# Moving the operand-difference and low-part subtractions of the projection phase from GpSimd to VectorE

A Trainium2 kernel in raw Bass, reviewed for correctness before it was run.

## The reference

~~~python
import numpy as np
import jax
import jax.numpy as jnp
def _softmax(x, axis=-1):
    return jax.nn.softmax(x, axis=axis)
def _gelu(x):
    return jax.nn.gelu(x, approximate=True)
def _silu(x):
    return jax.nn.silu(x)
def _sigmoid(x):
    return jax.nn.sigmoid(x)
def _layernorm(x, axis=-1, eps=1e-5):
    m = jnp.mean(x, axis=axis, keepdims=True)
    v = jnp.var(x, axis=axis, keepdims=True)
    return (x - m) / jnp.sqrt(v + eps)
def _scatter_add(tgt, idx, src, axis=0):
    return tgt.at[idx].add(src)
def _segment_sum(src, seg, n):
    return jax.ops.segment_sum(src, seg, n)
kernel_name = 'mk_adj_resnorm_d1_adj_512_8852c8'
def setup_inputs(seed: int = 0):
    np.random.seed(seed)
    _w = jnp.asarray
    def _rec_inputs():
        import jax
        import jax.numpy as jnp
        _gk = jax.random.key(seed)
        x = -0.000929 + 1 * jax.random.normal(jax.random.fold_in(_gk, 1), (8, 2048, 512), jnp.float32)
        _a = jax.random.bernoulli(jax.random.fold_in(_gk, 2), 0.0078125, (2048, 2048))
        adj = _a.astype(jnp.int32)
        return x, adj
    x, adj = _rec_inputs()
    def _L0_gnn_setup():
        import jax, jax.numpy as jnp
        import numpy as np
        B, K, DIN, DOUT = (32, 64, 512, 512)
        key = jax.random.key(seed)
        k1, k2, k3, k4 = jax.random.split(key, 4)
        x = jax.random.normal(k1, (B, K, DIN), dtype=jnp.float32)
        adj = jax.random.randint(k2, (K, K), 0, 2, dtype=jnp.int32)
        W = jax.random.normal(k3, (DOUT, 2 * DIN), dtype=jnp.float32) * 0.02
        b = jax.random.normal(k4, (DOUT,), dtype=jnp.float32) * 0.02
        return {'x': x, 'adj': adj, 'W': W, 'b': b}
    _L0_gnn_all = _L0_gnn_setup()
    _L0_gnn_in = {k: v for k, v in _L0_gnn_all.items() if k in ('W', 'b', )}
    del _L0_gnn_all
    return {
        "x": x,
        "adj": adj,
        "L0_gnn_W": _L0_gnn_in["W"],
        "L0_gnn_b": _L0_gnn_in["b"],
    }
def reference(x, adj, L0_gnn_W, L0_gnn_b):
    import jax
    import jax.numpy as jnp
    def _L0_gnn_ref(x, adj, W, b):
        import jax, jax.numpy as jnp
        import numpy as np
        B, K, DIN, DOUT = (32, 64, 512, 512)
        Din = x.shape[-1]
        Wi, Wj = (W[:, :Din], W[:, Din:])
        mi = jnp.einsum('bkd,od->bko', x, Wi)
        mj = jnp.einsum('bkd,od->bko', x, Wj)
        a = adj.astype(x.dtype)
        deg = a.sum(axis=1)
        out = deg[None, :, None] * (mi + b) + jnp.einsum('ij,bjo->bio', a, mj)
        return out
    x = _layernorm(x + _L0_gnn_ref(x, adj, L0_gnn_W, L0_gnn_b), axis=-1)
    return x
_drawn_inputs = setup_inputs
def setup_inputs(seed=0):
    import zlib
    import numpy as np
    out = dict(_drawn_inputs(seed))
    spreads = {}
    factors = {}
    for name, (base, spread) in spreads.items():
        noise = np.random.default_rng([zlib.crc32(name.encode()), seed]).standard_normal(out[name].shape)
        drawn = base * np.exp(spread * noise) if base else spread * noise
        out[name] = jnp.asarray(drawn.astype(out[name].dtype))
    for name, factor in factors.items():
        out[name] = (out[name] * factor).astype(out[name].dtype)
    return out
~~~

## The kernel before

This version passed the check below.

~~~python
import concourse.bass as bass
from concourse import mybir
from contextlib import ExitStack
def bass_adj_resnorm(nc, x, xt, adjt, wt, b, out):
    fp32 = mybir.dt.float32
    fp32r = mybir.dt.float32r
    bf16 = mybir.dt.bfloat16
    i32 = mybir.dt.int32
    u32 = mybir.dt.uint32
    i8 = mybir.dt.int8
    ALU = mybir.AluOpType
    ACT = mybir.ActivationFunctionType
    AX = mybir.AxisListType
    NB, N, D = x.shape
    DO = wt.shape[2]
    P = 128
    NT = N // P
    DK = D // P
    IB = N // DO
    TPB = DO // P
    GT = 4
    AB = 4
    NG = NT // GT
    NP = NT // 2
    TILES = NB * NT
    WARM_UP = 28
    NATIVE = 2
    LN = 7
    EPS = 1e-5
    HI_BITS = 0xFFFFF000
    S = 4096.0
    x_tiles = x.rearrange("b (t p) d -> (b t) p d", p=P)
    out_tiles = out.rearrange("b (t p) d -> (b t) p d", p=P)
    ctx = ExitStack()
    with ctx:
        def sb(name, shape, dt):
            return ctx.enter_context(nc.sbuf_tensor(name, shape, dt))
        def pb(name):
            return ctx.enter_context(nc.psum_tensor(name, [P, 512], fp32))
        def sem(name):
            return ctx.enter_context(nc.semaphore(name))
        mi_dram = nc.dram_tensor("mi_dram", [TILES, P, DO], fp32, kind="Internal").ap()
        adjT8 = sb("adjT8", [P, NT, N], i8)
        adjT = [sb(f"adjT{s}", [P, NT, P], fp32r) for s in range(2)]
        mj_hi = sb("mj_hi", [P, NT, DO], fp32r)
        mj_lo = sb("mj_lo", [P, NT, DO], fp32r)
        W_hi = sb("W_hi", [P, 2 * DK, DO], fp32r)
        W_lo = sb("W_lo", [P, 2 * DK, DO], fp32r)
        W_df = sb("W_df", [P, 2 * DK, DO], fp32r)
        x_raw = [sb(f"x_raw{s}", [P, D], fp32) for s in range(2)]
        x_top = sb("x_top", [P, D], fp32)
        x_hi = [sb(f"x_hi{s}", [P, D], fp32r) for s in range(2)]
        x_lo = [sb(f"x_lo{s}", [P, D], fp32r) for s in range(2)]
        x_df = [sb(f"x_df{s}", [P, D], fp32r) for s in range(2)]
        cross = [sb(f"cross{h}", [P, DO], fp32) for h in range(2)]
        mj = sb("mj", [P, DO], fp32)
        mi = sb("mi", [P, DO], fp32)
        mi_in = [sb(f"mi_in{s}", [P, DO], fp32) for s in range(2)]
        r = [sb(f"r{s}", [P, D], fp32) for s in range(GT)]
        adj_in = [sb(f"adj_in{s}", [P, DO], i32) for s in range(AB)]
        deg_part = [sb(f"deg_part{s}", [P, DO], fp32r) for s in range(2)]
        bias = sb("bias", [P, DO], fp32)
        deg = sb("deg", [P, NT], fp32)
        ones = sb("ones", [P, 2], fp32r)
        warm = sb("warm", [P, P], bf16)
        stats = sb("stats", [P, 6], fp32)
        mean_var = sb("mean_var", [P, 2], fp32)
        var_eps = sb("var_eps", [P, 1], fp32)
        std = sb("std", [P, 1], fp32)
        inv0 = sb("inv0", [P, 1], fp32)
        newton = sb("newton", [P, 2], fp32)
        inv_std = sb("inv_std", [P, 1], fp32)
        main_ps = [pb(f"main_ps{h}") for h in range(2)]
        cross_ps = [pb(f"cross_ps{h}") for h in range(2)]
        agg_ps = [pb(f"agg_ps{s}") for s in range(2)]
        deg_ps = pb("deg_ps")
        w_stage = [r[0], r[1], r[2], r[3], mi_in[0], mi_in[1], x_top, mi]
        scratch = [adjT8[:, 2 * q:2 * q + 2, N // 2:N].bitcast(fp32) for q in range(NT // 2)]
        w_top = scratch
        x_first = [adj_in[2][:, :].bitcast(fp32), adj_in[3][:, :].bitcast(fp32)]
        def halves(ap):
            return ap.rearrange("p (a d) -> p a d", a=2)
        w_loaded = [sem(f"w_loaded{c}") for c in range(2 * DK)]
        w_top_ready = sem("w_top_ready")
        w_hi_ready = sem("w_hi_ready")
        w_lo_ready = sem("w_lo_ready")
        w_ready = sem("w_ready")
        x_first_loaded = [sem(f"x_first_loaded{s}") for s in range(NATIVE)]
        b_loaded = sem("b_loaded")
        x_loaded = [sem(f"x_loaded{s}") for s in range(2)]
        x_top_ready = sem("x_top_ready")
        x_rest_ready = sem("x_rest_ready")
        x_parts_ready = sem("x_parts_ready")
        x_df_ready = sem("x_df_ready")
        cross_done = sem("cross_done")
        cross_ready = sem("cross_ready")
        main_done = sem("main_done")
        mj_ready = sem("mj_ready")
        mj_hi_ready = sem("mj_hi_ready")
        mj_lo_ready = sem("mj_lo_ready")
        mi_ready = sem("mi_ready")
        mi_stored = sem("mi_stored")
        mi_loaded = [sem(f"mi_loaded{s}") for s in range(2)]
        r_loaded = [sem(f"r_loaded{s}") for s in range(GT)]
        adj_loaded = [sem(f"adj_loaded{s}") for s in range(AB)]
        adj_cast = sem("adj_cast")
        deg_part_ready = sem("deg_part_ready")
        deg_in_psum = sem("deg_in_psum")
        deg_ready = sem("deg_ready")
        adjT_ready = sem("adjT_ready")
        zeroed = sem("zeroed")
        mib_ready = sem("mib_ready")
        res_ready = sem("res_ready")
        agg_done = sem("agg_done")
        sum_ready = sem("sum_ready")
        ln_step = sem("ln_step")
        std_ready = sem("std_ready")
        norm_ready = sem("norm_ready")
        out_stored = [sem(f"out_stored{s}") for s in range(GT)]
        block = ctx.enter_context(nc.Block())
        CHUNKS = IB * NT
        PROJ_CHUNKS = [0, 0, 2, 2, 2, 2, 2, 2, 2, 2, 2, 2, 2, 2, 2, 2]
        AGG_CHUNKS = [4, 3, 3, 3, 3, 4, 4, 4, 4, 4, 0, 0, 0, 0, 0, 0]
        def proj_chunks(t):
            first = sum(PROJ_CHUNKS[:t])
            return range(first, first + PROJ_CHUNKS[t])
        def agg_chunks(i):
            first = sum(PROJ_CHUNKS) + sum(AGG_CHUNKS[:i])
            return range(first, first + AGG_CHUNKS[i])
        def over_batches(eng, batch):
            batch(0)
            with eng.Fori(1, NB - 1) as bt:
                batch(bt)
            batch(NB - 1)
        def over_groups(eng, zero, final, group):
            if zero:
                for g in range(NG):
                    group(g)
            elif final:
                with eng.Fori(0, NG - 1) as g:
                    group(g)
                group(NG - 1)
            else:
                with eng.Fori(0, NG) as g:
                    group(g)
        def known(*v):
            return all(isinstance(a, int) for a in v)
        @block.sync
        def _(sp):
            def load_chunk(c):
                if c >= AB:
                    sp.wait_ge(adj_cast, c - AB + 1)
                    sp.wait_ge(deg_part_ready, c - AB + 1)
                sp.dma_start(adj_in[c % AB][:, :], adjt[c // NT, c % NT]).then_inc(adj_loaded[c % AB], 16)
            def store_mi(n):
                sp.wait_ge(mi_ready, n + 1)
                sp.dma_start(mi_dram[n], mi[:, :]).then_inc(mi_stored, 16)
            sp.dma_start(x_first[0], xt[0]).then_inc(x_first_loaded[0], 16)
            for c in range(DK, 2 * DK):
                sp.dma_start(w_stage[c][:, :], wt[c]).then_inc(w_loaded[c], 16)
            sp.dma_start(x_first[1], xt[1]).then_inc(x_first_loaded[1], 16)
            for c in range(DK):
                sp.dma_start(w_stage[c][:, :], wt[c]).then_inc(w_loaded[c], 16)
            for s in range(2):
                sp.dma_start(x_raw[s][:, :], xt[NATIVE + s]).then_inc(x_loaded[s], 16)
            sp.dma_start(bias[:, :], b.partition_broadcast(P)).then_inc(b_loaded, 16)
            for c in range(2):
                load_chunk(c)
            for n in range(NATIVE):
                sp.wait_ge(main_done, NATIVE + n + 1)
                load_chunk(2 + n)
                store_mi(n)
            def load_mi(m, u):
                sp.dma_start(mi_in[u % 2][:, :], mi_dram[m]).then_inc(mi_loaded[u % 2], 16)
            def load_r(m, u):
                sp.dma_start(r[u][:, :], x_tiles[m]).then_inc(r_loaded[u], 16)
            def batch(bt):
                zero = known(bt) and bt == 0
                base = NT * bt
                def proj(g):
                    for u in range(GT):
                        if zero and GT * g + u < NATIVE:
                            continue
                        if zero:
                            for c in proj_chunks(GT * g + u):
                                load_chunk(c + AB)
                        store_mi(base + GT * g + u)
                over_groups(sp, zero, False, proj)
                sp.wait_ge(mi_stored, 16 * (base + 2))
                for u in range(2):
                    load_mi(base + u, u)
                for u in range(GT - 1):
                    if not zero:
                        sp.wait_ge(out_stored[u], 16 * NG * bt)
                    load_r(base + u, u)
                def agg(g):
                    for u in range(GT):
                        i = GT * g + u
                        m = base + i
                        begin = known(g) and g == 0
                        ending = known(g) and g == NG - 1
                        if begin and u == 0:
                            sp.wait_ge(mi_stored, 16 * (base + NT))
                        if not (ending and u >= GT - 2):
                            sp.wait_ge(res_ready, m + 1)
                            load_mi(m + 2, u)
                        if not (ending and u >= 1):
                            if not (zero and begin and u == 0):
                                sp.wait_ge(out_stored[(u + 3) % GT], 16 * (NG * bt + g + (u + 3) // GT))
                            load_r(m + 3, (u + 3) % GT)
                        if zero:
                            for c in agg_chunks(i):
                                if c + AB < CHUNKS:
                                    load_chunk(c + AB)
                        sp.wait_ge(norm_ready, m + 1)
                        sp.dma_start(out_tiles[m], r[u][:, :]).then_inc(out_stored[u], 16)
                agg(0)
                if zero:
                    for g in range(1, NG - 1):
                        agg(g)
                else:
                    with sp.Fori(1, NG - 1) as g:
                        agg(g)
                agg(NG - 1)
            over_batches(sp, batch)
            for u in range(GT):
                sp.wait_ge(out_stored[u], 16 * NG * NB)
        @block.gpsimd
        def _(pool):
            pool.memset(warm[:, :], 0.0).then_inc(zeroed, 1)
            pool.memset(ones[:, :].bitcast(fp32), 1.0).then_inc(zeroed, 1)
            def difference(n, s):
                pool.wait_ge(x_parts_ready, 2 * (n - NATIVE) + 2)
                pool.tensor_tensor(x_df[s][:, :], x_top[:, :], x_lo[s][:, :].bitcast(fp32),
                                   ALU.subtract).then_inc(x_df_ready, 1)
            def rest_of_mj(n, t):
                pool.wait_ge(mj_hi_ready, n + 1)
                pool.tensor_tensor(mj_lo[:, bass.ds(t, 1), :].rearrange("p t d -> p (t d)"), mj[:, :],
                                   mj_hi[:, bass.ds(t, 1), :].rearrange("p t d -> p (t d)").bitcast(fp32),
                                   ALU.subtract).then_inc(mj_lo_ready, 1)
            def add_bias(m, u, turn):
                pool.wait_ge(mi_loaded[u % 2], turn)
                pool.tensor_tensor(mi_in[u % 2][:, :], mi_in[u % 2][:, :], bias[:, :], ALU.add).then_inc(mib_ready, 1)
            difference(NATIVE, 0)
            def batch(bt):
                zero = known(bt) and bt == 0
                final = known(bt) and bt == NB - 1
                def proj(g):
                    for u in range(GT):
                        if zero and GT * g + u < NATIVE:
                            continue
                        n = NT * bt + GT * g + u
                        if not (final and known(g) and g == NG - 1 and u == GT - 1):
                            difference(n + 1, (u + 1) % 2)
                        rest_of_mj(n, GT * g + u)
                over_groups(pool, zero, final, proj)
                if zero:
                    pool.wait_ge(b_loaded, 16)
                with pool.Fori(0, NP) as k:
                    for u in range(2):
                        add_bias(NT * bt + 2 * k + u, u, 16 * (NP * bt + k + 1))
            over_batches(pool, batch)
        @block.tensor
        def _(pe):
            def project_native(n, h):
                into = main_ps[h] if n == 0 else cross_ps[h]
                if h == 0:
                    pe.wait_ge(x_first_loaded[n], 16)
                for k in range(DK):
                    c = (1 - h) * DK + k
                    if n == 0:
                        pe.wait_ge(w_loaded[c], 16)
                    last = nc.tensor.matmul(into[:, :], x_first[n][:, k * P:(k + 1) * P], w_stage[c][:, :],
                                            start=(k == 0), stop=(k == DK - 1))
                last.then_inc(main_done, 1)
            def project(n, s, h, first):
                half = 1 - h
                if first:
                    pe.wait_ge(w_ready, (h + 1) * DK)
                if h == 0:
                    pe.wait_ge(x_df_ready, n - NATIVE + 1)
                if first:
                    pe.wait_ge(mj_ready if h == 0 else mi_ready, NATIVE)
                else:
                    pe.wait_ge(cross_ready, 2 * (n - NATIVE) - 1 + h)
                for k in range(DK):
                    last = nc.tensor.matmul(cross_ps[h][:, :], x_df[s][:, k * P:(k + 1) * P],
                                            W_df[:, half * DK + k, :], start=(k == 0), stop=(k == DK - 1))
                last.then_inc(cross_done, 1)
                if first:
                    pe.wait_ge(w_hi_ready, (h + 1) * DK)
                    pe.wait_ge(w_lo_ready, (h + 1) * DK)
                pe.wait_ge(mj_ready if h == 0 else mi_ready, n)
                for k in range(DK):
                    nc.tensor.matmul(main_ps[h][:, :], x_hi[s][:, k * P:(k + 1) * P],
                                     W_hi[:, half * DK + k, :], start=(k == 0), stop=False)
                    last = nc.tensor.matmul(main_ps[h][:, :], x_lo[s][:, k * P:(k + 1) * P],
                                            W_lo[:, half * DK + k, :], start=False, stop=(k == DK - 1))
                last.then_inc(main_done, 1)
            def degrees(q):
                pe.wait_ge(deg_part_ready, NT * (q + 1))
                for t in range(TPB):
                    last = nc.tensor.matmul(deg_ps[:, 2 * t:2 * t + 2], deg_part[q % 2][:, t * P:(t + 1) * P], ones[:, :],
                                            start=True, stop=True)
                last.then_inc(deg_in_psum, 1)
            def aggregate(bt, i, s, first, wait_free):
                m = NT * bt + i
                if wait_free:
                    pe.wait_ge(sum_ready, m - 1)
                pe.wait_ge(adjT_ready, m + 1)
                if first:
                    pe.wait_ge(mj_lo_ready, NT * bt + NT - 1 - NATIVE)
                for j in range(NT):
                    if first and j == NT - 1:
                        pe.wait_ge(mj_lo_ready, NT * bt + NT - NATIVE)
                    for part in (mj_hi, mj_lo):
                        last = nc.tensor.matmul(agg_ps[s][:, :], adjT[s][:, j, :], part[:, j, :],
                                                start=(j == 0 and part is mj_hi),
                                                stop=(j == NT - 1 and part is mj_lo))
                last.then_inc(agg_done, 1)
            def batch(bt):
                zero = known(bt) and bt == 0
                final = known(bt) and bt == NB - 1
                def proj(g):
                    for u in range(GT):
                        if zero and GT * g + u < NATIVE:
                            continue
                        n = NT * bt + GT * g + u
                        for h in range(2):
                            project(n, u % 2, h, zero and GT * g + u == NATIVE)
                            if zero and g == 2 and u == 3 and h == 0:
                                degrees(0)
                over_groups(pe, zero, False, proj)
                if zero:
                    for i in range(NT):
                        if i == 2:
                            degrees(1)
                        if i == 7:
                            degrees(2)
                        if i == 11:
                            degrees(3)
                        aggregate(0, i, i % 2, i == 0, i >= 2)
                else:
                    for i in range(2):
                        aggregate(bt, i, i, i == 0, True)
                    with pe.Fori(1, NP) as k:
                        for i in range(2):
                            aggregate(bt, 2 * k + i, i, False, True)
            pe.wait_ge(zeroed, 2)
            with pe.Fori(0, WARM_UP // 4) as _:
                for _ in range(4):
                    nc.tensor.matmul(agg_ps[0][:, 0:P], warm[:, :], warm[:, :], start=True, stop=True)
            for h in range(2):
                for n in range(NATIVE):
                    project_native(n, h)
            over_batches(pe, batch)
        @block.scalar
        def _(act):
            def copy_w_hi(c, order):
                act.wait_ge(w_top_ready, order + 1)
                nc.scalar.activation(halves(W_hi[:, c, :]), w_top[order], ACT.Copy).then_inc(w_hi_ready, 1)
            def native_mj_hi(n):
                act.wait_ge(main_done, n + 1)
                nc.scalar.activation(mj_hi[:, n, :], (main_ps if n == 0 else cross_ps)[0][:, :],
                                     ACT.Copy).then_inc(mj_hi_ready, 1)
            def native_mi(n):
                act.wait_ge(main_done, NATIVE + n + 1)
                if n:
                    act.wait_ge(mi_stored, 16 * n)
                nc.scalar.activation(mi[:, :], (main_ps if n == 0 else cross_ps)[1][:, :],
                                     ACT.Copy).then_inc(mi_ready, 1)
            def parts(n, s):
                act.wait_ge(x_top_ready, n - NATIVE + 1)
                if not (known(n) and n < NATIVE + 2):
                    act.wait_ge(main_done, 2 * n - 2)
                nc.scalar.activation(x_hi[s][:, :], x_top[:, :], ACT.Copy).then_inc(x_parts_ready, 1)
                act.wait_ge(x_rest_ready, n - NATIVE + 1)
                nc.scalar.activation(x_lo[s][:, :], x_raw[s][:, :], ACT.Copy, scale=S).then_inc(x_parts_ready, 1)
            def load_x(n, s):
                act.wait_ge(x_parts_ready, 2 * (n - NATIVE) - 2)
                act.dma_start(x_raw[s][:, :], xt[n]).then_inc(x_loaded[s], 16)
            def take_cross(n, h):
                act.wait_ge(cross_done, 2 * (n - NATIVE) + 1 + h)
                act.wait_ge(mj_ready if h == 0 else mi_ready, n)
                nc.scalar.activation(cross[h][:, :], cross_ps[h][:, :], ACT.Copy).then_inc(cross_ready, 1)
            def top_of_mj(n, t):
                act.wait_ge(mj_ready, n + 1)
                nc.scalar.activation(mj_hi[:, bass.ds(t, 1), :].rearrange("p t d -> p (t d)"), mj[:, :],
                                     ACT.Copy).then_inc(mj_hi_ready, 1)
            def cast_chunk(c):
                s = c % AB
                act.wait_ge(adj_loaded[s], 16 * (c // AB + 1))
                q, j = c // NT, c % NT
                nc.scalar.activation(adjT8[:, j, q * DO:(q + 1) * DO], adj_in[s][:, :], ACT.Copy).then_inc(adj_cast, 1)
            def widen(i, s, chunks):
                if chunks is not None:
                    act.wait_ge(adj_cast, chunks)
                nc.scalar.activation(adjT[s][:, :, :], adjT8[:, :, bass.ds(i * P, P)], ACT.Copy).then_inc(adjT_ready, 1)
            def root(m):
                act.wait_ge(ln_step, LN * m + 3)
                nc.scalar.activation(std[:, :], var_eps[:, :], ACT.Sqrt).then_inc(std_ready, 1)
            for order in range(DK):
                copy_w_hi(DK + order, order)
            native_mj_hi(0)
            copy_w_hi(0, DK)
            native_mj_hi(1)
            parts(NATIVE, 0)
            load_x(NATIVE + 2, 0)
            native_mi(0)
            for order in range(1, DK):
                copy_w_hi(order, DK + order)
            native_mi(1)
            def batch(bt):
                zero = known(bt) and bt == 0
                final = known(bt) and bt == NB - 1
                def proj(g):
                    last_group = known(g) and g == NG - 1
                    for u in range(GT):
                        t = GT * g + u
                        n = NT * bt + t
                        if zero and t < NATIVE:
                            continue
                        if not (final and last_group and u == GT - 1):
                            parts(n + 1, (u + 1) % 2)
                        take_cross(n, 0)
                        if not (final and last_group and u >= GT - 3):
                            load_x(n + 3, (u + 1) % 2)
                        if zero:
                            for c in proj_chunks(t)[:-1]:
                                cast_chunk(c)
                        take_cross(n, 1)
                        top_of_mj(n, t)
                        if zero:
                            cast_chunk(proj_chunks(t)[-1])
                        if last_group and u in (0, 2):
                            widen(u // 2, u // 2, NT if zero else None)
                over_groups(act, zero, True, proj)
                if zero:
                    for i in range(NT):
                        for c in agg_chunks(i):
                            cast_chunk(c)
                        if i < NT - 2:
                            act.wait_ge(agg_done, i + 1)
                            widen(i + 2, i % 2, NT * ((i + 2) // TPB + 1))
                        root(i)
                else:
                    with act.Fori(0, NP - 1) as k:
                        for i in range(2):
                            m = NT * bt + 2 * k + i
                            act.wait_ge(agg_done, m + 1)
                            widen(2 * k + i + 2, i, None)
                            root(m)
                    for i in range(2):
                        root(NT * bt + NT - 2 + i)
            over_batches(act, batch)
        @block.vector
        def _(dve):
            def split_w(c, order):
                top = w_top[order]
                dve.wait_ge(w_loaded[c], 16)
                nc.vector.tensor_scalar(top.bitcast(u32), halves(w_stage[c][:, :]).bitcast(u32),
                                        HI_BITS, None, ALU.bitwise_and).then_inc(w_top_ready, 1)
                dve.wait_ge(w_top_ready, order + 1)
                nc.vector.tensor_tensor(halves(W_lo[:, c, :]), halves(w_stage[c][:, :]), top,
                                        ALU.subtract).then_inc(w_lo_ready, 1)
                dve.wait_ge(w_lo_ready, order + 1)
                nc.vector.scalar_tensor_tensor(halves(W_df[:, c, :]), top, 1.0 / S,
                                               halves(W_lo[:, c, :]).bitcast(fp32),
                                               ALU.mult, ALU.subtract).then_inc(w_ready, 1)
            def native_mj_lo(n):
                dve.wait_ge(main_done, n + 1)
                dve.wait_ge(mj_hi_ready, n + 1)
                nc.vector.tensor_tensor(mj_lo[:, n, :], (main_ps if n == 0 else cross_ps)[0][:, :],
                                        mj_hi[:, n, :].bitcast(fp32), ALU.subtract).then_inc(mj_ready, 1)
            def split_x(n, s, turn):
                dve.wait_ge(x_loaded[s], turn)
                if not (known(n) and n == NATIVE):
                    dve.wait_ge(x_parts_ready, 2 * (n - NATIVE))
                    dve.wait_ge(x_df_ready, n - NATIVE)
                nc.vector.tensor_scalar(x_top[:, :].bitcast(u32), x_raw[s][:, :].bitcast(u32),
                                        HI_BITS, None, ALU.bitwise_and).then_inc(x_top_ready, 1)
                dve.wait_ge(x_top_ready, n - NATIVE + 1)
                nc.vector.tensor_tensor(x_raw[s][:, :], x_raw[s][:, :], x_top[:, :],
                                        ALU.subtract).then_inc(x_rest_ready, 1)
            def combine_mj(n):
                dve.wait_ge(main_done, 2 * n + 1)
                dve.wait_ge(cross_ready, 2 * (n - NATIVE) + 1)
                if not (known(n) and n == NATIVE):
                    dve.wait_ge(mj_lo_ready, n - NATIVE)
                nc.vector.scalar_tensor_tensor(mj[:, :], main_ps[0][:, :], 1.0 + 1.0 / S, cross[0][:, :],
                                               ALU.mult, ALU.subtract).then_inc(mj_ready, 1)
            def combine_mi(n):
                dve.wait_ge(main_done, 2 * n + 2)
                dve.wait_ge(cross_ready, 2 * (n - NATIVE) + 2)
                dve.wait_ge(mi_stored, 16 * n)
                nc.vector.scalar_tensor_tensor(mi[:, :], main_ps[1][:, :], 1.0 + 1.0 / S, cross[1][:, :],
                                               ALU.mult, ALU.subtract).then_inc(mi_ready, 1)
            def count_chunk(c):
                s = c % AB
                dve.wait_ge(adj_loaded[s], 16 * (c // AB + 1))
                q = c // NT
                part = deg_part[q % 2]
                if c % NT == 0:
                    if q >= 2:
                        dve.wait_ge(deg_in_psum, q - 1)
                    nc.vector.tensor_copy(part[:, :], adj_in[s][:, :]).then_inc(deg_part_ready, 1)
                else:
                    dve.wait_ge(deg_part_ready, c)
                    nc.vector.tensor_tensor(part[:, :], part[:, :].bitcast(fp32), adj_in[s][:, :],
                                            ALU.add).then_inc(deg_part_ready, 1)
            def take_degrees(q):
                dve.wait_ge(deg_in_psum, q + 1)
                nc.vector.tensor_copy(deg[:, q * TPB:(q + 1) * TPB],
                                      deg_ps[:, 0:2 * TPB].rearrange("p (t c) -> p t c", c=2)[:, :, 0]
                                      ).then_inc(deg_ready, 1)
            def residual(m, i, u, turn):
                dve.wait_ge(mib_ready, m + 1)
                dve.wait_ge(r_loaded[u], turn)
                if known(m) and m < NT:
                    dve.wait_ge(deg_ready, m // TPB + 1)
                nc.vector.scalar_tensor_tensor(r[u][:, :], mi_in[u % 2][:, :], deg[:, bass.ds(i, 1)], r[u][:, :],
                                               ALU.mult, ALU.add).then_inc(res_ready, 1)
            def normalise(m, u, s):
                dve.wait_ge(res_ready, m + 1)
                dve.wait_ge(agg_done, m + 1)
                nc.vector.tensor_tensor(r[u][:, :], agg_ps[s][:, :], r[u][:, :], ALU.add).then_inc(sum_ready, 1)
                dve.drain()
                nc.vector.bn_stats(stats[:, :], r[u][:, :]).then_inc(ln_step, 1)
                dve.drain()
                nc.vector.bn_aggr(mean_var[:, :], stats[:, :]).then_inc(ln_step, 1)
                dve.wait_ge(ln_step, LN * m + 2)
                nc.vector.tensor_scalar_add(var_eps[:, :], mean_var[:, 1:2], EPS).then_inc(ln_step, 1)
                dve.wait_ge(std_ready, m + 1)
                nc.vector.reciprocal(inv0[:, :], std[:, :]).then_inc(ln_step, 1)
                dve.wait_ge(ln_step, LN * m + 4)
                nc.vector.scalar_tensor_tensor(newton[:, 0:1], inv0[:, :], var_eps[:, :], inv0[:, :],
                                               ALU.mult, ALU.mult).then_inc(ln_step, 1)
                dve.wait_ge(ln_step, LN * m + 5)
                nc.vector.tensor_scalar(newton[:, 1:2], newton[:, 0:1], -0.5, 1.5,
                                        ALU.mult, ALU.add).then_inc(ln_step, 1)
                dve.wait_ge(ln_step, LN * m + 6)
                nc.vector.tensor_tensor(inv_std[:, :], inv0[:, :], newton[:, 1:2], ALU.mult).then_inc(ln_step, 1)
                dve.wait_ge(ln_step, LN * m + 7)
                nc.vector.tensor_scalar(r[u][:, :], r[u][:, :], mean_var[:, 0:1], inv_std[:, :],
                                        ALU.subtract, ALU.mult).then_inc(norm_ready, 1)
            for order in range(DK):
                split_w(DK + order, order)
            native_mj_lo(0)
            split_w(0, DK)
            native_mj_lo(1)
            split_x(NATIVE, 0, 16)
            for order in range(1, DK):
                split_w(order, DK + order)
            split_x(NATIVE + 1, 1, 16)
            def batch(bt):
                zero = known(bt) and bt == 0
                final = known(bt) and bt == NB - 1
                def proj(g):
                    for u in range(GT):
                        t = GT * g + u
                        n = NT * bt + t
                        if zero and t < NATIVE:
                            continue
                        combine_mj(n)
                        if not (final and known(g) and g == NG - 1 and u >= GT - 2):
                            split_x(n + 2, u % 2, 16 * (NP * bt + 2 * g + u // 2 + 1))
                        if zero:
                            for c in proj_chunks(t)[:-1]:
                                count_chunk(c)
                        combine_mi(n)
                        if zero:
                            count_chunk(proj_chunks(t)[-1])
                        if zero and g == 3 and u == 1:
                            take_degrees(0)
                over_groups(dve, zero, final, proj)
                base = NT * bt
                residual(base, 0, 0, 16 * (NG * bt + 1))
                def agg(g):
                    for u in range(GT):
                        i = GT * g + u
                        m = base + i
                        if zero:
                            for c in agg_chunks(i):
                                count_chunk(c)
                            if i == 2:
                                take_degrees(1)
                            if i == 7:
                                take_degrees(2)
                            if i == 11:
                                take_degrees(3)
                        ending = known(g) and g == NG - 1 and u == GT - 1
                        if not ending:
                            residual(m + 1, i + 1, (u + 1) % GT, 16 * (NG * bt + g + 1 + (u + 1) // GT))
                        normalise(m, u, u % 2)
                if zero:
                    for g in range(NG):
                        agg(g)
                else:
                    with dve.Fori(0, NG - 1) as g:
                        agg(g)
                    agg(NG - 1)
            over_batches(dve, batch)
def kernel(**inputs):
    import numpy as _np
    import concourse.bacc as _bacc
    from concourse import mybir as _mybir
    from concourse.bass_utils import run_bass_kernel_spmd as _run
    x = _np.asarray(inputs["x"])
    adj = _np.asarray(inputs["adj"])
    w = _np.asarray(inputs["L0_gnn_W"])
    nb, n, d = x.shape
    do = w.shape[0]
    p = 128
    laid = {
        "x": x,
        "xt": x.reshape(nb * n // p, p, d // p, p).transpose(0, 3, 2, 1).reshape(nb * n // p, p, d),
        "adjt": adj.reshape(n // do, do, n // p, p).transpose(0, 2, 3, 1),
        "wt": w.reshape(do, 2 * d // p, p).transpose(1, 2, 0),
        "b": _np.asarray(inputs["L0_gnn_b"]),
    }
    nc = _bacc.Bacc("TRN2", target_bir_lowering=False, num_devices=1, dynamic_dma_scratch_size=4096)
    arrays, args = {}, []
    for name in ("x", "xt", "adjt", "wt", "b"):
        a = _np.ascontiguousarray(laid[name])
        arrays[f"in_{name}"] = a
        args.append(nc.dram_tensor(f"in_{name}", a.shape, _mybir.dt.from_np(a.dtype), kind="ExternalInput").ap())
    args.append(nc.dram_tensor("out_0", x.shape, _mybir.dt.float32, kind="ExternalOutput").ap())
    bass_adj_resnorm(nc, *args)
    r = _run(nc, [arrays], core_ids=[0])
    return r.results[0]["out_0"]
~~~

## The change

The projection needs a combined operand `x_df` for each node tile and a low part `mj_lo` for each projected tile, and both were computed on GpSimd. This version computes them on VectorE. `x_df` is formed inside `split_x` as `x_top - S * x_raw`, directly from the remainder and without waiting for ScalarE's `x_lo`, and `rest_of_mj` runs between `split_x` and `combine_mi`. GpSimd keeps only the memsets and the bias addition, and an added wait on `cross_done` protects the double-buffered `x_df`.

~~~diff
--- before.py
+++ after.py
@@ -228,33 +228,13 @@
         @block.gpsimd
         def _(pool):
             pool.memset(warm[:, :], 0.0).then_inc(zeroed, 1)
             pool.memset(ones[:, :].bitcast(fp32), 1.0).then_inc(zeroed, 1)
-            def difference(n, s):
-                pool.wait_ge(x_parts_ready, 2 * (n - NATIVE) + 2)
-                pool.tensor_tensor(x_df[s][:, :], x_top[:, :], x_lo[s][:, :].bitcast(fp32),
-                                   ALU.subtract).then_inc(x_df_ready, 1)
-            def rest_of_mj(n, t):
-                pool.wait_ge(mj_hi_ready, n + 1)
-                pool.tensor_tensor(mj_lo[:, bass.ds(t, 1), :].rearrange("p t d -> p (t d)"), mj[:, :],
-                                   mj_hi[:, bass.ds(t, 1), :].rearrange("p t d -> p (t d)").bitcast(fp32),
-                                   ALU.subtract).then_inc(mj_lo_ready, 1)
             def add_bias(m, u, turn):
                 pool.wait_ge(mi_loaded[u % 2], turn)
                 pool.tensor_tensor(mi_in[u % 2][:, :], mi_in[u % 2][:, :], bias[:, :], ALU.add).then_inc(mib_ready, 1)
-            difference(NATIVE, 0)
             def batch(bt):
                 zero = known(bt) and bt == 0
-                final = known(bt) and bt == NB - 1
-                def proj(g):
-                    for u in range(GT):
-                        if zero and GT * g + u < NATIVE:
-                            continue
-                        n = NT * bt + GT * g + u
-                        if not (final and known(g) and g == NG - 1 and u == GT - 1):
-                            difference(n + 1, (u + 1) % 2)
-                        rest_of_mj(n, GT * g + u)
-                over_groups(pool, zero, final, proj)
                 if zero:
                     pool.wait_ge(b_loaded, 16)
                 with pool.Fori(0, NP) as k:
                     for u in range(2):
@@ -476,13 +456,22 @@
                 dve.wait_ge(x_loaded[s], turn)
                 if not (known(n) and n == NATIVE):
                     dve.wait_ge(x_parts_ready, 2 * (n - NATIVE))
                     dve.wait_ge(x_df_ready, n - NATIVE)
+                    dve.wait_ge(cross_done, 2 * (n - NATIVE) - 2)
                 nc.vector.tensor_scalar(x_top[:, :].bitcast(u32), x_raw[s][:, :].bitcast(u32),
                                         HI_BITS, None, ALU.bitwise_and).then_inc(x_top_ready, 1)
                 dve.wait_ge(x_top_ready, n - NATIVE + 1)
                 nc.vector.tensor_tensor(x_raw[s][:, :], x_raw[s][:, :], x_top[:, :],
                                         ALU.subtract).then_inc(x_rest_ready, 1)
+                dve.wait_ge(x_rest_ready, n - NATIVE + 1)
+                nc.vector.scalar_tensor_tensor(x_df[s][:, :], x_raw[s][:, :], -S, x_top[:, :],
+                                               ALU.mult, ALU.add).then_inc(x_df_ready, 1)
+            def rest_of_mj(n, t):
+                dve.wait_ge(mj_hi_ready, n + 1)
+                nc.vector.tensor_tensor(mj_lo[:, bass.ds(t, 1), :].rearrange("p t d -> p (t d)"), mj[:, :],
+                                        mj_hi[:, bass.ds(t, 1), :].rearrange("p t d -> p (t d)").bitcast(fp32),
+                                        ALU.subtract).then_inc(mj_lo_ready, 1)
             def combine_mj(n):
                 dve.wait_ge(main_done, 2 * n + 1)
                 dve.wait_ge(cross_ready, 2 * (n - NATIVE) + 1)
                 if not (known(n) and n == NATIVE):
@@ -563,8 +552,9 @@
                             continue
                         combine_mj(n)
                         if not (final and known(g) and g == NG - 1 and u >= GT - 2):
                             split_x(n + 2, u % 2, 16 * (NP * bt + 2 * g + u // 2 + 1))
+                        rest_of_mj(n, t)
                         if zero:
                             for c in proj_chunks(t)[:-1]:
                                 count_chunk(c)
                         combine_mi(n)
~~~

## The check

The check is the build for the chip, then a run in the instruction-level simulator with its race detector on. The run must end, and the outputs must be finite and agree with the reference within bounds. The ways it can end:

A. it passes
B. a data race: two accesses to the same memory (SBUF, PSUM or DRAM) that nothing orders, a PSUM bank conflict among them
C. a semaphore race: a wait that different increments can meet, or an increment or clear that is not ordered with a wait and can change what the wait sees
D. deadlock or hang: instructions wait on each other for ever, whether the build finds the cycle, the simulator stops, or the run times out
E. NaN or inf turns up in an output or on the way
F. wrong values: finite, but they differ from the reference by more than the check allows
G. a read of memory that was never written or still holds another tile's data, or an access out of bounds
H. the build refuses the kernel: no space, an operand or instruction that the hardware rules do not allow, or a check of the builder such as low-precision accumulation
I. the chip stops the program with an error

## The review, before the run

**Least trusted: what `x_df_ready` used to carry.** In the old code GpSimd's `difference(n)` waited for `x_parts_ready >= 2*(n-NATIVE)+2`, which means both ScalarE writes of `parts(n)`. PE's wait on `x_df_ready` therefore also covered `x_hi[s]` and `x_lo[s]`. PE never waits on `x_parts_ready` itself. Now `x_df_ready` comes from `split_x(n)` on VectorE, which waits only for `parts(n-1)`.

Take the first split tile, n = NATIVE = 2, h = 0. Before the main matmuls that read `x_hi[0]` and `x_lo[0]`, PE waits for:
- `w_ready >= 4`, which says nothing about `parts(2)`.
- `x_df_ready >= 1`, from VectorE. `split_x(2)` skips the `x_parts_ready` wait, and VectorE's last news of ScalarE is `mj_hi_ready >= 2`.
- `mj_ready >= 2`, from `native_mj_lo(1)`, which is also limited to `native_mj_hi(1)`.
- `w_hi_ready >= 4` and `w_lo_ready >= 4`. The four `w_hi` copies precede `parts(NATIVE, 0)` on ScalarE.

ScalarE runs `parts(NATIVE, 0)` after `native_mj_hi(1)`. No chain orders its two activations before PE's reads. The `mi_ready >= 2` wait would cover them, but it guards h = 1 only. Later tiles are covered indirectly: `cross_ready >= 2*(n-NATIVE)-1` comes from `take_cross(n-1, 0)`, which ScalarE issues after `parts(n)`.

**Second doubtful place: reuse of `x_raw`.** The new instruction reads `x_raw[s]`, which the old difference did not. `load_x(n, s)` refills that buffer after only `x_parts_ready >= 2*(n-NATIVE)-2`, so it waits for ScalarE's `parts(n-2)`.

`x_lo(n-2)` and `x_df(n-2)` both become eligible at the same `x_rest_ready` increment, on different engines. ScalarE never waits on `x_df_ready`. In the prologue, `parts(NATIVE, 0); load_x(NATIVE + 2, 0)` starts a DMA into `x_raw[0]` that nothing orders against VectorE's read for tile 2.

In steady state, `load_x(n+3)` follows `take_cross(n, 0)`. That proves `x_df(n)` and `combine_mj(n-1)`, whereas `x_df(n+1)` is needed. `combine_mi(n-1)` would prove it, but ScalarE waits for `mi_ready >= n` only in `take_cross(n, 1)`, after the load.

Likely timing hides both overlaps: a DMA has roughly 2 µs of fixed cost (the Trainium skill, "DMA: Bandwidth & Descriptors"), and PE runs four cross matmuls first. The values would probably be right, but the accesses remain unordered.

**Checked and safe.**
- `x_df[s]` reuse: `cross_done >= 2*(n-NATIVE)-2` is exactly both halves of tile n-2. It is 0 for n = 3, which is harmless.
- `x_top` reuse: `x_parts_ready >= 2*(n-NATIVE)` and `x_df_ready >= n-NATIVE` cover its readers.
- VectorE self-dependencies: the waits on `x_top_ready` and `x_rest_ready` precede the dependent reads.
- `mj` reuse: `rest_of_mj(n-1)` waits for `mj_hi_ready >= n`, and `combine_mj(n)` waits for `mj_lo_ready >= n-NATIVE`. Both readers are covered.
- `mj_lo_ready` rises once per tile from n = 2, so `aggregate`'s limits of 16*bt+13 and 16*bt+14 still hold.
- Deadlock: `split_x(n+2)` needs both cross matmuls of tile n. The second needs `cross_ready >= 2*(n-NATIVE)`, from `take_cross(n-1, 1)`, which needs `combine_mi(n-2)`. `rest_of_mj(n)` needs `top_of_mj(n)`, which needs `combine_mj(n)` and `combine_mi(n-1)`, both already issued. In batch 0 the chunks ScalarE casts first were released two tiles earlier. No cycle appears.
- Numerics: the mask leaves at most 12 significant bits in the remainder, so multiplying by 4096 is exact and `x_df` rounds once, as before.
- Operands: the forms match the existing `W_df` and old `mj_lo` instructions, and all start at partition 0.
- GpSimd's `add_bias` keeps its own `mi_loaded` and `b_loaded` waits.

Chances: A 6%, B 87%, C 1%, D 2%, E 1%, F 1%, G 1%, H 1%, I 0%.

Forecast: B

## The result

The version failed with a data race.

~~~text
RaceCondition: Single-core race (core 0)
WRITE(x_raw0) without proper synchronization with prior op READ(x_raw0) which is DVE instruction #20, but this WRITE is only synchronized with DVE instructions through #19. The current op is SDMA packets on HWDGE queue of Activation (qActDynamicHW) engines 0,1,2,3,4,5,6,7,8,9,10,11,12,13,14,15 (#0 on engine 0).
Prior Instruction I-3733 : DVE TensorScalarPtr wait:S[x_rest_ready]>=1 out=[dt.float32r@x_df0_set:[[512, 128], [1, 512]]] in=[dt.float32@x_raw0_set:[[512, 128], [1, 512]], -4096, dt.float32@x_top_set:[[512, 128], [1, 512]]] op0=AluOpType.mult reverse0=False op1=AluOpType.add reverse1=False apply_transpose=False is_tensor_scalar_addr=False is_scalar_tensor_tensor=True is_tensor_tensor_scan=False negate_second_output=False  update:S[x_df_ready]++1
Current Instruction I-2607 : ACT DMACopy wait:S[x_parts_ready]>=2 out=[dt.float32@x_raw0_set:[[512, 128], [1, 512]]] in=[dt.float32@in_xt_set+262144:[[512, 128], [1, 512]]] queue=qActDynamicHW mode=Copy oob_is_err=True cce_op=AluOpType.bypass single_packet=False ant_dge_precooked=True  update:S[x_loaded0]+=16
~~~

## The repair

A later version passed the same check. Against the failing version:

~~~diff
--- before.py
+++ after.py
@@ -270,6 +270,8 @@
                 if first:
                     pe.wait_ge(w_hi_ready, (h + 1) * DK)
                     pe.wait_ge(w_lo_ready, (h + 1) * DK)
+                if h == 0:
+                    pe.wait_ge(x_parts_ready, 2 * (n - NATIVE) + 2)
                 pe.wait_ge(mj_ready if h == 0 else mi_ready, n)
                 for k in range(DK):
                     nc.tensor.matmul(main_ps[h][:, :], x_hi[s][:, k * P:(k + 1) * P],
@@ -358,6 +360,7 @@
                 nc.scalar.activation(x_lo[s][:, :], x_raw[s][:, :], ACT.Copy, scale=S).then_inc(x_parts_ready, 1)
             def load_x(n, s):
                 act.wait_ge(x_parts_ready, 2 * (n - NATIVE) - 2)
+                act.wait_ge(x_df_ready, n - NATIVE - 1)
                 act.dma_start(x_raw[s][:, :], xt[n]).then_inc(x_loaded[s], 16)
             def take_cross(n, h):
                 act.wait_ge(cross_done, 2 * (n - NATIVE) + 1 + h)
@@ -457,13 +460,14 @@
                 if not (known(n) and n == NATIVE):
                     dve.wait_ge(x_parts_ready, 2 * (n - NATIVE))
                     dve.wait_ge(x_df_ready, n - NATIVE)
-                    dve.wait_ge(cross_done, 2 * (n - NATIVE) - 2)
                 nc.vector.tensor_scalar(x_top[:, :].bitcast(u32), x_raw[s][:, :].bitcast(u32),
                                         HI_BITS, None, ALU.bitwise_and).then_inc(x_top_ready, 1)
                 dve.wait_ge(x_top_ready, n - NATIVE + 1)
                 nc.vector.tensor_tensor(x_raw[s][:, :], x_raw[s][:, :], x_top[:, :],
                                         ALU.subtract).then_inc(x_rest_ready, 1)
                 dve.wait_ge(x_rest_ready, n - NATIVE + 1)
+                if not (known(n) and n < NATIVE + 2):
+                    dve.wait_ge(cross_done, 2 * (n - NATIVE) - 2)
                 nc.vector.scalar_tensor_tensor(x_df[s][:, :], x_raw[s][:, :], -S, x_top[:, :],
                                                ALU.mult, ALU.add).then_inc(x_df_ready, 1)
             def rest_of_mj(n, t):
~~~

## Which parts matter

Each of these was run through the same check:

- the repair without its part at lines 460 to 460 (from `dve.wait_ge(cross_done, 2 * (n - NATIVE) - 2)`) of the failing version: passed the check
- only the part of the repair at lines 361 to 361 (from `act.dma_start(x_raw[s][:, :], xt[n]).then_inc(x_loaded[s], 16)`) of the failing version: failed with a data race ("RaceCondition: Single-core race (core 0) / READ(x_hi0) without proper synchronization with prior op WRITE(x_hi0) which is Activation instruction #8, but this READ is only synchronized with Activation instructions through #7. / Prior Instruction I-2603 : ACT Activation wait:S[x_top_ready]>=1 out=[dt.float32r@x_hi0_set:[[512, 128], [1, 512]]] in=[dt.float32@x_top_set:[[512, 128], [1, 512]], 0, 1, 0] func=ActivationFunctionType.Copy  update:S[x_parts_ready]++1")
- the repair without its part at lines 273 to 273 (from `pe.wait_ge(mj_ready if h == 0 else mi_ready, n)`) of the failing version: failed with a data race ("RaceCondition: Single-core race (core 0) / READ(x_hi0) without proper synchronization with prior op WRITE(x_hi0) which is Activation instruction #8, but this READ is only synchronized with Activation instructions through #7. / Prior Instruction I-2603 : ACT Activation wait:S[x_top_ready]>=1 out=[dt.float32r@x_hi0_set:[[512, 128], [1, 512]]] in=[dt.float32@x_top_set:[[512, 128], [1, 512]], 0, 1, 0] func=ActivationFunctionType.Copy  update:S[x_parts_ready]++1")
- the repair without its part at lines 467 to 467 (from `nc.vector.scalar_tensor_tensor(x_df[s][:, :], x_raw[s][:, :], -S, x_to`) of the failing version: failed with a data race ("RaceCondition: Single-core race (core 0) / WRITE(x_df0) without proper synchronization with prior op READ(x_df0) which is PE instruction #57, but this WRITE is only synchronized with PE instructions through #56. / Prior Instruction I-988 :  PE Matmult wait:S[mi_ready]>=2 out=[dt.float32@cross_ps1_set:[[512, 128], [1, 512]]] in=[dt.float32r@W_df_set:[[4096, 128], [1, 512]], dt.float32r@x_df0_set:[[512, 128], [1, 128]]] start_tensor_calc=True stop_tensor_calc=False tile_size=(128, 128) tile_position=(0, 0) ")
- only the part of the repair at lines 273 to 273 (from `pe.wait_ge(mj_ready if h == 0 else mi_ready, n)`) of the failing version: failed with a data race, as before
- only the part of the repair at lines 460 to 460 (from `dve.wait_ge(cross_done, 2 * (n - NATIVE) - 2)`) of the failing version: failed with a data race, as before

## Why

**The fault.** Moving the difference from GpSimd to VectorE changed which buffers it reads and which orderings its semaphore carries. At least two pairs of accesses were left without an order, and the tool reported one of them first.

**The reported race, on `x_raw0`.** The old difference read `x_top` and `x_lo`. The new one, `nc.vector.scalar_tensor_tensor(x_df[s][:, :], x_raw[s][:, :], -S, x_top[:, :],`, reads `x_raw[s]`.

The refill in `load_x` still waits only for `act.wait_ge(x_parts_ready, 2 * (n - NATIVE) - 2)`. The flagged DMA waits for 2 and its source offset is 262144. At 65536 elements per tile that is tile 4, so it is the prologue's `load_x(NATIVE + 2, 0)`.

On VectorE the prologue issues twelve `split_w` instructions, one `native_mj_lo`, three more of `split_w`, and another `native_mj_lo`, 17 in all. `split_x(2)` then gives #18 (mask), #19 (remainder) and #20 (the new read).

ScalarE's `x_lo` activation waits for `x_rest_ready`, so `x_parts_ready >= 2` proves #19. Both `x_lo` and #20 start from that same increment, and ScalarE never waits on `x_df_ready`. The DMA is therefore ordered after #19 but not after #20, as the message says.

**A second race behind it, on `x_hi0`.** The old `x_df_ready` came after `x_parts_ready`, so PE's wait on it also covered `x_hi` and `x_lo`. The new increment does not.

With only the `load_x` part of the repair, the tool reports PE's read of `x_hi0` against Activation #8, synchronised through #7. ScalarE's order is four `copy_w_hi`, `native_mj_hi(0)`, `copy_w_hi(0, DK)` and `native_mj_hi(1)`, which makes seven. So #8 is the `x_hi` write of `parts(NATIVE, 0)`.

**What cures it.**
- `act.wait_ge(x_df_ready, n - NATIVE - 1)` counts tiles 2 to n-2, so the buffer's last VectorE reader is done before the refill. This is a real ordering and covers every trip.
- `pe.wait_ge(x_parts_ready, 2 * (n - NATIVE) + 2)` restores what the old chain gave PE. Without it the `x_hi0` race returns.

Each of these two alone fails, on the other's race.

**What does not cure it.** The repair also moves the `cross_done` wait down to just before the `x_df` write. Keeping the original wait at line 460 as well still passes, so its removal is not part of the cure.

The wait itself must exist. The repair without the line 467 part has no `cross_done` wait and fails on `x_df0` at PE #57. That is the first h = 1 cross matmul of tile 2, after 28 warm-up, 16 native and 12 further matmuls. `combine_mj(2)` proves PE only through #56. The failing version already had this wait, so this race was never its fault. The `n < NATIVE + 2` guard drops only waits for 0 or less.

**Not settled.** The failing version plus only the two new waits, with the `cross_done` wait left at line 460, was not run. The repair without its `load_x` wait was not run either. The tool showed only the earliest instances. From the code, the `x_raw` race recurs in steady state, whereas PE's reads of later tiles are already covered through `cross_ready`. That would make the PE wait necessary for the first split tile only (not run).

## On a chip

Nothing in the program orders the DMA after VectorE's read, or on the first split tile PE's reads after ScalarE's writes, so a late reader or writer could silently give wrong products. The Trainium skill (DMA: Bandwidth & Descriptors) gives a DMA issued from ScalarE a first-byte latency of about 0.6 µs, which probably hides the `x_raw0` overlap. No chip run is shown, so harm is possible but not demonstrated.

## The review in hindsight

The forecast was right, and the review named the reported pair exactly: the prologue's `load_x(NATIVE + 2, 0)` against VectorE's read of `x_raw[0]` for tile 2. The deciding step was noticing that `x_lo` and `x_df` become eligible at the same `x_rest_ready` increment on different engines, so `x_parts_ready` no longer speaks for all readers of `x_raw`.

It also found the independent second race, on `x_hi[0]` at tile 2, with the argument that the partial repairs later confirmed. It listed the `cross_done` wait as the line that protects `x_df`, and the run without any such wait bears that out.

It gave least trust to the PE reads and put the `x_raw` refill second, while the tool reached the refill first; both were real races, so that order was no error. The remark that the values would probably be right rests on timing that no run shown measured.

## What to carry to other kernels

When a computation moves to another engine, list every ordering its completion semaphore used to imply, because waiters may have relied on it for buffers the instruction never wrote. When the moved instruction reads a different source buffer, add it as a reader there and check each refill of that buffer against it. When one increment releases two readers on two engines, check that each is proved finished before reuse. After one race is fixed, keep looking: here each of the two new waits alone left the other race standing.
